# A change to a kernel

A Trainium2 kernel in Tile for eight cores. Each change is traced through the code before it is run; then its result is given, and at the end why.

## The reference

~~~python
import numpy as np
import jax
import jax.numpy as jnp
def _softmax(x, axis=-1):
    return jax.nn.softmax(x, axis=axis)
def _gelu(x):
    return jax.nn.gelu(x, approximate=True)
def _silu(x):
    return jax.nn.silu(x)
def _sigmoid(x):
    return jax.nn.sigmoid(x)
def _layernorm(x, axis=-1, eps=1e-05):
    m = jnp.mean(x, axis=axis, keepdims=True)
    v = jnp.var(x, axis=axis, keepdims=True)
    return (x - m) / jnp.sqrt(v + eps)
def _scatter_add(tgt, idx, src, axis=0):
    return tgt.at[idx].add(src)
def _segment_sum(src, seg, n):
    return jax.ops.segment_sum(src, seg, n)
kernel_name = 'mk_cond_resid_d2_seqx_r2_6e4bb0'
def setup_float32(seed: int=0):
    np.random.seed(seed)
    _w = jnp.asarray
    def _rec_inputs():
        import jax
        import jax.numpy as jnp
        _rk = jax.random.key(0)
        x = -1.528e-05 + 0.9999 * jax.random.normal(jax.random.fold_in(_rk, 1), (128, 128, 512), jnp.float32)
        _lenS = 128 - jax.random.randint(jax.random.fold_in(_rk, 7), (128,), 0, max(1, 128 // 4) + 1, jnp.int32)
        _lenS2 = 128 - jax.random.randint(jax.random.fold_in(_rk, 8), (128,), 0, max(1, 128 // 4) + 1, jnp.int32)
        cond_1024 = -0.00608245 + 1.00131 * jax.random.normal(jax.random.fold_in(_rk, 11), (128, 512), jnp.float32)
        return (x, cond_1024)
    x, cond_1024 = _rec_inputs()
    def _L0_cond_setup():
        import jax, jax.numpy as jnp
        import numpy as np
        LATENT = 512
        key = jax.random.key(0)
        k1, k2, k3, k4 = jax.random.split(key, 4)
        B, T, D = (64, 256, LATENT)
        h_t = jax.random.normal(k1, (B, D), dtype=jnp.float32)
        z = jax.random.normal(k2, (B, T, D), dtype=jnp.float32)
        bound = 1.0 / np.sqrt(2 * D)
        W = jax.random.uniform(k3, (D, 2 * D), minval=-bound, maxval=bound, dtype=jnp.float32)
        b = jax.random.uniform(k4, (D,), minval=-bound, maxval=bound, dtype=jnp.float32)
        alpha = jnp.full((D,), 0.1, dtype=jnp.float32)
        return {'h_t': h_t, 'z': z, 'W': W, 'b': b, 'alpha': alpha}
    _L0_cond_all = _L0_cond_setup()
    _L0_cond_in = {k: v for k, v in _L0_cond_all.items() if k in ('W', 'b', 'alpha')}
    del _L0_cond_all
    def _L1_cond_setup():
        import jax, jax.numpy as jnp
        import numpy as np
        N, T, D, H = (64, 256, 512, 512)
        key = jax.random.key(0)
        k1, k2, k3, k4 = jax.random.split(key, 4)
        x = jax.random.normal(k1, (N, T, D), dtype=jnp.float32)
        h0 = jax.random.normal(k2, (N, H), dtype=jnp.float32)
        Wx = jax.random.normal(k3, (D, H), dtype=jnp.float32) / jnp.sqrt(jnp.float32(D))
        Wh = jax.random.normal(k4, (H, H), dtype=jnp.float32) / jnp.sqrt(jnp.float32(H))
        b = jnp.zeros((H,), dtype=jnp.float32)
        return {'x': x, 'h0': h0, 'Wx': Wx, 'Wh': Wh, 'b': b}
    _L1_cond_all = _L1_cond_setup()
    _L1_cond_in = {k: v for k, v in _L1_cond_all.items() if k in ('Wx', 'Wh', 'b')}
    del _L1_cond_all
    return {'x': x, 'cond_1024': cond_1024, 'L0_cond_W': _L0_cond_in['W'], 'L0_cond_b': _L0_cond_in['b'], 'L0_cond_alpha': _L0_cond_in['alpha'], 'L1_cond_Wx': _L1_cond_in['Wx'], 'L1_cond_Wh': _L1_cond_in['Wh'], 'L1_cond_b': _L1_cond_in['b']}
def reference_float32(x, cond_1024, L0_cond_W, L0_cond_b, L0_cond_alpha, L1_cond_Wx, L1_cond_Wh, L1_cond_b):
    import jax
    import jax.numpy as jnp
    def _L0_cond_ref(h_t, z, W, b, alpha):
        import jax, jax.numpy as jnp
        import numpy as np
        LATENT = 512
        D = h_t.shape[-1]
        Wh = W[:, :D]
        Wz = W[:, D:]
        leak = 1.0 - alpha
        def step(h, z_t):
            gate = jax.nn.sigmoid(h @ Wh.T + z_t @ Wz.T + b)
            h_new = jnp.tanh(h * leak + gate * z_t)
            return (h_new, h_new)
        _, hs = jax.lax.scan(step, h_t, jnp.swapaxes(z, 0, 1))
        return jnp.swapaxes(hs, 0, 1)
    def _L1_cond_ref(x, h0, Wx, Wh, b):
        import jax, jax.numpy as jnp
        import numpy as np
        N, T, D, H = (64, 256, 512, 512)
        xw = jnp.einsum('ntd,dh->nth', x, Wx) + b
        def step(prev_h, xw_t):
            next_h = jnp.tanh(xw_t + prev_h @ Wh)
            return (next_h, next_h)
        _, hs = jax.lax.scan(step, h0, jnp.swapaxes(xw, 0, 1))
        return jnp.swapaxes(hs, 0, 1)
    x = x + _L0_cond_ref(cond_1024, x, L0_cond_W, L0_cond_b, L0_cond_alpha)
    x = x + _L1_cond_ref(x, cond_1024, L1_cond_Wx, L1_cond_Wh, L1_cond_b)
    return x
_drawn_inputs = setup_float32
def setup_float32(seed=0):
    import zlib
    import numpy as np
    out = dict(_drawn_inputs(seed))
    spreads = {'L0_cond_alpha': (0.10000000149011612, 0.6), 'L1_cond_b': (0.0, 0.1)}
    factors = {'L0_cond_b': 26.719}
    for name, (base, spread) in spreads.items():
        noise = np.random.default_rng([zlib.crc32(name.encode()), seed]).standard_normal(out[name].shape)
        drawn = base * np.exp(spread * noise) if base else spread * noise
        out[name] = jnp.asarray(drawn.astype(out[name].dtype))
    for name, factor in factors.items():
        out[name] = (out[name] * factor).astype(out[name].dtype)
    return out
def setup_inputs():
    return {k: jnp.asarray(v).astype(jnp.bfloat16) for k, v in setup_float32(0).items()}
def reference(**inputs):
    out = reference_float32(**{k: v.astype(jnp.float32) for k, v in inputs.items()})
    return jax.tree.map(lambda v: v.astype(jnp.bfloat16), out)
~~~

## The kernel

This version passes the check below.

~~~python
from concourse import bass, mybir
F32 = mybir.dt.float32
BF = mybir.dt.bfloat16
ACTF = mybir.ActivationFunctionType
ALU = mybir.AluOpType
ENG = mybir.EngineType
T = 128
NB = 16
D = 512
B = 16
LAG = 5
def input_shard_spec():
    return {
        "x": (("core_a", "core_b", "hbm"), None, None),
        "cond_1024": (("core_a", "core_b", "hbm"), None),
    }
def kernel(tc, ins, outs):
    nc = tc.nc
    out = outs[0]
    x = ins["x"]
    pe, act, dve, pool, sp = nc.tensor, nc.scalar, nc.vector, nc.gpsimd, nc.sync
    from contextlib import ExitStack
    es = ExitStack()
    with es:
        cst = es.enter_context(tc.tile_pool(name="cst", bufs=1))
        recvp = es.enter_context(tc.tile_pool(name="recvp", bufs=1))
        ring = es.enter_context(tc.tile_pool(name="ring", bufs=1))
        psum = es.enter_context(tc.tile_pool(name="psum", bufs=1, space=bass.MemoryType.PSUM))
        ident = cst.tile([128, 128], BF, name="ident")
        wT = cst.tile([128, 8, 512], BF, name="wT")
        wx = cst.tile([128, 4, 512], BF, name="wx")
        wh = cst.tile([128, 4, 512], BF, name="wh")
        wnat = [cst.tile([128, 1024], BF, name=f"wnat{o}") for o in range(4)]
        zeros = cst.tile([128, 512], BF, name="zeros")
        condn = cst.tile([16, 512], BF, name="condn")
        small = cst.tile([12, 128], BF, name="small")
        cols = cst.tile([128, 12], F32, name="cols")
        leak = cst.tile([128, 4, 16], F32, name="leak")
        b1rep = cst.tile([128, 2, 4, 16], BF, name="b1rep")
        b0rep = cst.tile([128, 4, 8, 16], BF, name="b0rep")
        warm = cst.tile([128, 8], F32, name="warm")
        hinit = cst.tile([128, 4, 16], BF, name="hinit")
        GRP = ((0, 1), (1, 3), (3, 4))
        sg = [cst.tile([128, 16 * (b - a), 2], F32, name=f"sg{a}") for a, b in GRP]
        PIECES = [(8 * j, 8) for j in range(NB - 3)] + [(104, 4), (108, 4), (112, 4), (116, 4), (120, 4), (124, 2), (126, 2)]
        recv_b = [recvp.tile([128, 8, 512], BF, name=f"recv{j}") for j in range(NB)]
        recv = [recv_b[a // 8][16 * (a % 8):16 * (a % 8 + n)] for a, n in PIECES]
        def ptile(shape, dt, tag, bufs=1):
            return psum.tile(shape, dt, name=tag, tag=tag, bufs=bufs)
        def rtile(shape, dt, tag, bufs):
            return ring.tile(shape, dt, name=tag, tag=tag, bufs=bufs)
        u1 = ptile([128, 4, 8, 1, 16], F32, "u1")
        u2 = [ptile([128, 8, 2, 16], F32, f"u2{r}") for r in range(2)]
        u3 = ptile([128, 4, 8, 1, 16], F32, "u3")
        wbank = [ptile([128, 2, 4, 4, 16], F32, f"w{r}") for r in range(2)]
        def u_blk(g, j):
            if g == 1:
                return u2[j % 2]
            return (u1, u2, u3)[g][:, j % 4]
        def u_m(m, j):
            g, mm = ((0, 0), (1, 0), (1, 1), (2, 0))[m]
            return u_blk(g, j)[:, :, mm, :]
        xs_t = {}
        def load_x(j, eng=None):
            t = rtile([128, 512], BF, "xs", 4)
            (eng or sp).dma_start(out=t[:], in_=x[:, 8 * j:8 * j + 8, :].rearrange("b t d -> t b d"))
            xs_t[j] = t
        xT_t, ZL_t, H0_t, X1_t, H1_t, YT_t, Y_t = ({} for _ in range(7))
        tt = ptile([128, 2, 4, 128], BF, "tt")
        def in_transpose(j, c):
            if c == 0:
                xT_t[j] = rtile([128, 4, 8, 16], BF, "xT", 4)
            pe.transpose(tt[:, 0, c, :], xs_t[j][:, 128 * c:128 * c + 128], ident[:])
        def in_evac(j, c, n=1):
            dve.tensor_copy(xT_t[j][:, c:c + n].rearrange("p c t b -> p c (t b)"), tt[:, 0, c:c + n, :])
        def zfill(j, c):
            if c == 0:
                ZL_t[j] = rtile([128, 8, 4, 16, 2], F32, "ZL", 3)
            pool.tensor_copy(ZL_t[j][:, :, c, :, 0], xT_t[j][:, c, :, :])
        def ubias(j, m, eng=None):
            (dve.tensor_copy if eng is None else eng.copy)(u_m(m, j), b0rep[:, m])
        def proj0(j, m, k):
            pe.matmul(u_m(m, j), wT[:, 4 + k, 128 * m:128 * m + 128], xT_t[j][:, k],
                      start=False, stop=False, skip_group_check=True)
        def wsl(a, b, m):
            q, i0 = divmod(a, 4)
            sl = slice(i0, i0 + b - a)
            if q == T // 4 - 1 and m >= 2:
                return u2[0][:, sl, m - 2, :]
            return wbank[q % 2][:, 0, sl, m, :]
        def wbias(q, h):
            s = slice(2 * h, 2 * h + 2)
            dve.tensor_copy(wbank[q % 2][:, 0, s], b1rep[:])
        def wbias_last(half):
            dst = wbank[1][:, 0, :, 0:2, :] if half == 0 else u2[0][:, 0:4]
            dve.tensor_copy(dst, b1rep[:, 0:1, 2 * half:2 * half + 2, :].to_broadcast([128, 4, 2, 16]))
        def proj1(a, b, m, k):
            j, i0 = divmod(a, 8)
            pe.matmul(wsl(a, b, m), wx[:, k, 128 * m:128 * m + 128],
                      X1_t[j][:, k, i0:i0 + b - a, :],
                      start=False, stop=False, skip_group_check=True)
        def h0_prev(t, k):
            if t == 0:
                return hinit[:, k, :]
            j, i = divmod(t - 1, 8)
            return H0_t[j][:, k, i, :]
        def h1_prev(t, k):
            if t == 0:
                return hinit[:, k, :]
            j, i = divmod(t - 1, 8)
            return H1_t[j][:, k, i, :]
        def hl(t):
            j, i = divmod(t, 8)
            src = hinit[:] if t == 0 else H0_t[(t - 1) // 8][:, :, (t - 1) % 8, :]
            dve.tensor_tensor(ZL_t[j][:, i, :, :, 1], src, leak[:], ALU.mult)
        def mm0(t, k, m):
            j, i = divmod(t, 8)
            pe.matmul(u_m(m, j)[:, i, :], wT[:, k, 128 * m:128 * m + 128], h0_prev(t, k),
                      start=False, stop=False, skip_group_check=True)
        PH1 = [(0, 0), (0, 1), (0, 2), (0, 3)]
        PH2 = [(1, 0), (2, 0), (1, 1), (2, 1)]
        PH3 = [(3, 0), (3, 1), (1, 2), (2, 2), (3, 2), (1, 3), (2, 3), (3, 3)]
        v3 = None
        def l0_sig(t):
            j, i = divmod(t, 8)
            for g, (a, b) in enumerate(GRP):
                act.activation(sg[g][:, :, 1], u_blk(g, j)[:, i].rearrange("p c b -> p (c b)"), ACTF.Sigmoid)
        def l0_scan(t, vt):
            j, i = divmod(t, 8)
            for g, (a, b) in enumerate(GRP):
                dve.tensor_tensor_scan(vt[g][:].rearrange("p n w -> p (n w)"),
                                       sg[g][:].rearrange("p n w -> p (n w)"),
                                       ZL_t[j][:, i, a:b].rearrange("p c b w -> p (c b w)"),
                                       0.0, ALU.mult, ALU.add)
        def l0_tanh(t, vt):
            j, i = divmod(t, 8)
            if i == 0:
                H0_t[j] = rtile([128, 4, 8, 16], BF, "H0", 3)
            for g, (a, b) in enumerate(GRP):
                act.activation(H0_t[j][:, a:b, i, :], vt[g][:, :, 1].rearrange("p (c b) -> p c b", c=b - a), ACTF.Tanh)
        def x1add(a, b):
            j, i = divmod(a, 8)
            if i == 0:
                X1_t[j] = rtile([128, 4, 8, 16], BF, "X1", 4)
            s = slice(i, i + b - a)
            pool.tensor_tensor(X1_t[j][:, :, s, :], xT_t[j][:, :, s, :], H0_t[j][:, :, s, :], ALU.add)
        def mm1(t, m, k):
            q, i = divmod(t, 4)
            if q < T // 4 - 1:
                pe.matmul(wbank[q % 2][:, :, i, m, :], wh[:, k, 128 * m:128 * m + 128],
                          h1_prev(t, k).unsqueeze(1).to_broadcast([128, 2, 16]),
                          start=False, stop=False, skip_group_check=True)
            else:
                pe.matmul(wsl(t, t + 1, m)[:, 0], wh[:, k, 128 * m:128 * m + 128], h1_prev(t, k),
                          start=False, stop=False, skip_group_check=True)
        def l1_act(t, half=None):
            q, i = divmod(t, 4)
            j, i8 = divmod(t, 8)
            if i8 == 0:
                H1_t[j] = rtile([128, 4, 8, 16], BF, "H1", 3)
            if half is None:
                act.activation(H1_t[j][:, :, i8, :], wbank[q % 2][:, 0, i, :, :], ACTF.Tanh)
            else:
                src = wbank[1][:, 0, i, 0:2, :] if half == 0 else u2[0][:, i]
                act.activation(H1_t[j][:, 2 * half:2 * half + 2, i8, :], src, ACTF.Tanh)
        def ysum(a, b, cs=slice(0, 4)):
            j, i = divmod(a, 8)
            if j not in YT_t:
                YT_t[j] = rtile([128, 4, 8, 16], BF, "YT", 3)
                if j >= NB - 3:
                    pool.memset(YT_t[j][:], 0.0)
            s = slice(i, i + b - a)
            dve.tensor_tensor(YT_t[j][:, cs, s, :], X1_t[j][:, cs, s, :], H1_t[j][:, cs, s, :], ALU.add)
        def out_pe(j, c):
            if j not in Y_t:
                Y_t[j] = rtile([128, 512], BF, "Y", 3)
            pe.transpose(tt[:, 1, c, :], YT_t[j][:, c].rearrange("p t b -> p (t b)"), ident[:])
        def out_evac(p, c, n=1):
            a, st = PIECES[p]
            j, i = divmod(a, 8)
            r = slice(16 * i, 16 * (i + st))
            dve.tensor_copy(Y_t[j][r, 128 * c:128 * (c + n)].rearrange("p (c n) -> p c n", n=128), tt[r, 1, c:c + n, :])
        cc = es.enter_context(tc.collective(replica_groups=[list(range(8))], shared_outs=[r[:] for r in recv_b], sems=len(PIECES)))
        def send(p):
            a, n = PIECES[p]
            inc = cc.remote_dma_broadcast_einops(recv[p], Y_t[a // 8][16 * (a % 8):16 * (a % 8 + n)], remote_sem=cc.sems[p], repeat="R p f -> S p R f")
            cc.wait_inc(cc.sems[p], inc, acquire=[recv[p]])
        def store(p, steps=None, eng=None):
            a, n = PIECES[p]
            if n == 8:
                for r in range(8):
                    sp.dma_start(out=out[16 * r:16 * r + 16, a:a + 8, :].rearrange("b t d -> t b d"),
                                 in_=recv[p][:, r, :])
            else:
                for t in (steps or range(n)):
                    (eng or sp).dma_start(out=out[:, a + t, :].rearrange("(r b) d -> b r d", r=8),
                                          in_=recv[p][16 * t:16 * t + 16])
        def zero_bank(tile, n=1, w=512):
            for _ in range(n):
                pe.matmul(tile, zeros[:, 0:128], zeros[:, 0:w], start=True, stop=False, skip_group_check=True)
        W = ins["L0_cond_W"]
        with tc.manual_schedule(engines={ENG.PE, ENG.Activation, ENG.DVE, ENG.Pool}):
            sp.dma_start(out=wnat[0][:], in_=W[0:128, :])
            act.dma_start(out=wnat[1][:], in_=W[128:256, :])
            load_x(0)
            act.dma_start(out=wnat[2][:], in_=W[256:384, :])
            sp.dma_start(out=small[0:4, :], in_=ins["L0_cond_b"][:].rearrange("(c p) -> c p", c=4))
            act.dma_start(out=condn[:], in_=ins["cond_1024"][:, :])
            sp.dma_start(out=wnat[3][:], in_=W[384:512, :])
            dve.memset(zeros[:], 0.0)
            dve.memset(ident[:], 1.0)
            pool.affine_select(out=ident[:], in_=ident[:], pattern=[[-1, 128]], compare_op=ALU.is_equal,
                               fill=0.0, base=0, channel_multiplier=1)
            act.activation(warm[:], zeros[:, 0:8], ACTF.Sigmoid)
            sp.dma_start(out=small[4:8, :], in_=ins["L0_cond_alpha"][:].rearrange("(c p) -> c p", c=4))
            sp.dma_start(out=small[8:12, :], in_=ins["L1_cond_b"][:].rearrange("(c p) -> c p", c=4))
            load_x(1)
            sp.dma_start(out=wx[:], in_=ins["L1_cond_Wx"][:, :].rearrange("(k p) o -> p k o", p=128))
            load_x(2)
            sp.dma_start(out=wh[:], in_=ins["L1_cond_Wh"][:, :].rearrange("(k p) o -> p k o", p=128))
            for g in range(3):
                dve.memset(sg[g][:], 0.0)
            for u in (u1, u3):
                zero_bank(u[:].rearrange("p r t c b -> p (r t c b)"), 2)
            for u in u2:
                zero_bank(u[:].rearrange("p t c b -> p (t c b)"), 1, 256)
            def wtr(o, hf):
                n = 2 * o + 1 - hf
                pt = ptile([128, 2, 4, 128], BF, "v3") if n % 3 == 2 else \
                    wbank[n % 3][:].bitcast(BF).rearrange("p a t m b -> p (a t m b)").rearrange(
                        "p (a c n) -> p a c n", a=2, c=4)
                for kk in range(4):
                    pe.transpose(pt[:, 0, kk, :], wnat[o][:, 128 * (4 * hf + kk):128 * (4 * hf + kk) + 128], ident[:])
                (dve.tensor_copy if hf else act.copy)(wT[:, 4 * hf:4 * hf + 4, 128 * o:128 * o + 128], pt[:, 0])
            def pr(m):
                for k in range(4):
                    proj0(0, m, k)
            wtr(0, 1)
            wtr(0, 0)
            wtr(1, 1)
            for c in range(4):
                in_transpose(0, c)
            in_evac(0, 0, 4)
            for c in range(4):
                zfill(0, c)
            wtr(1, 0)
            pc = tt[:].rearrange("p a c n -> p a (c n)")
            for c in range(4):
                pe.transpose(pc[:, 1, 16 * c:16 * c + 16], condn[:, 128 * c:128 * c + 128], ident[:16, :16])
            pe.transpose(pc[:, 1, 64:76], small[:], ident[:12, :12])
            dve.tensor_copy(hinit[:].rearrange("p c b -> p (c b)"), pc[:, 1, 0:64])
            dve.tensor_copy(cols[:], pc[:, 1, 64:76])
            dve.tensor_copy(b0rep[:].rearrange("p m t b -> p m (t b)"), cols[:, 0:4].unsqueeze(2).to_broadcast([128, 4, 128]))
            for m in range(4):
                ubias(0, m, act)
            dve.tensor_scalar(leak[:], cols[:, 4:8].unsqueeze(2).to_broadcast([128, 4, 16]), -1.0, 1.0, ALU.mult, ALU.add)
            wtr(2, 1)
            wtr(2, 0)
            pr(0)
            pr(1)
            hl(0)
            wtr(3, 1)
            wtr(3, 0)
            pr(2)
            pr(3)
            dve.tensor_copy(b1rep[:], cols[:, 8:12].unsqueeze(1).unsqueeze(3).to_broadcast([128, 2, 4, 16]))
            for q in (0, 1):
                zero_bank(wbank[q][:].rearrange("p a t m b -> p (a t m b)"))
            hole = []
            for t in range(T):
                j, i = divmod(t, 8)
                i4 = t % 4
                if i == 0 and j + 3 < NB:
                    load_x(j + 3)
                if i4 == 3 and t < T - 1:
                    x1add(t - 3, t)
                if t >= T - 2:
                    x1add(*((T - 4, T - 2) if t == T - 2 else (T - 2, T - 1)))
                late = [(0, 3)] if i == 3 else []
                ev = []
                if t < T:
                    for km in PH1:
                        if km not in late:
                            mm0(t, *km)
                for f in hole:
                    f()
                hole = []
                c = i // 2
                tr = []
                if t < 2:
                    for cc_ in (2 * t, 2 * t + 1):
                        tr.append(lambda cc_=cc_: in_transpose(1, cc_))
                    ev.append(lambda t=t: in_evac(1, 2 * t, 2))
                elif j == 0 and i in (2, 3, 4, 5):
                    tr.append(lambda i=i: in_transpose(2, i - 2))
                    ev.append(lambda i=i: in_evac(2, i - 2))
                elif j > 0 and i % 2 == 0 and j + 2 < NB:
                    tr.append(lambda j=j, c=c: in_transpose(j + 2, c))
                    ev.append(lambda j=j, c=c: in_evac(j + 2, c))
                if t < 109:
                    jo, io = divmod(t - 13, 8)
                    op = [(jo, io // 2)] if jo >= 0 and io % 2 == 0 else []
                else:
                    op = {109: [(12, 0)], 110: [(12, 1)], 111: [(12, 2), (12, 3)]}.get(t, [])
                    p, ip = divmod(t - 113, 4)
                    if p >= 0 and ip < 2:
                        op = [(13 + p, 0)] if ip == 0 else [(13 + p, 1), (13 + p, 2), (13 + p, 3)]
                for p, c in op:
                    tr.append(lambda p=p, c=c: out_pe(PIECES[p][0] // 8, c))
                if op:
                    ev.append(lambda p=op[0][0], c=op[0][1], n=len(op): out_evac(p, c, n))
                if t < T:
                    for km in PH2 + PH3 + late:
                        mm0(t, *km)
                    v3 = ptile([128, 16, 2], F32, "v3")
                    vt = [rtile([128, 16, 2], F32, "v1", 1), rtile([128, 32, 2], F32, "v2", 1), v3]
                    l0_sig(t)
                    if j + 1 < NB and i in (1, 2, 5):
                        ubias(j + 1, {1: 1, 2: 0, 5: 2}[i], act)
                    l0_scan(t, vt)
                    l0_tanh(t, vt)
                    if j + 1 < NB and i == 2:
                        ubias(j + 1, 3, act)
                    if i4 in (2, 3) and t < T - 2:
                        wbias(t // 4, i4 - 2)
                    if t in (T - 7, T - 3):
                        wbias_last(1 if t == T - 7 else 0)
                    if t + 1 < T:
                        hl(t + 1)
                if t > 0 and i4 == 0 and t <= T:
                    x1add(t - 1, t)
                la, lb = [], []
                s = t - LAG
                if 0 <= s < T:
                    la = [lambda m=m, k=k: mm1(s, m, k) for m in range(4) for k in range(4)]
                if i4 in (0, 1):
                    q = t // 4 - 1
                    if 0 <= q < T // 4:
                        lb = [lambda q=q, n=n: proj1(4 * q, 4 * q + 4, n // 4, n % 4) for n in (range(0, 9) if i4 == 0 else range(9, 16))]
                        if i4 == 0:
                            hole, lb = lb[7:], lb[:7]
                if t >= T - 2:
                    lb = [lambda n=n: proj1(T - 4, T - 2, n // 4, n % 4)
                          for n in (range(0, 4) if t == T - 2 else range(4, 16))]
                if j + 1 < NB:
                    pl, ph = {1: ([], [(1, 0)]), 2: ([(1, 1), (1, 2)], [(1, 3)]),
                              3: ([(0, 0), (0, 1), (0, 2)], [(3, 0)]), 5: ([], [(3, 1)]),
                              6: ([(2, 0), (2, 1)], [(3, 2)]), 7: ([(2, 2), (2, 3), (0, 3)], [(3, 3)])}.get(i, ([], []))
                    lb += [lambda j=j, m=m, k=k: proj0(j + 1, m, k) for m, k in pl]
                    hole += [lambda j=j, m=m, k=k: proj0(j + 1, m, k) for m, k in ph]
                if t < LAG:
                    need = 1600 - 256 - (64 if i4 in (0, 1) else 128) * len(lb) - (256 if t < 2 else 128) - 128
                    dz = wbank[1][:, 1].rearrange("p t m b -> p (t m b)")
                    while need > 0:
                        n = min(need, 256)
                        lb.append(lambda n=n, dz=dz: pe.matmul(dz[:, 0:n], zeros[:, 0:128], zeros[:, 0:n], start=False, stop=False,
                                                        skip_group_check=True))
                        need -= n
                head = 8 if i4 == 0 or t == T - 2 else 9 if i == 3 else 0
                for f in la[:head]:
                    f()
                la = la[head:]
                na, nb = len(la), len(lb)
                ia = 0
                for ib in range(nb):
                    upto = (ib * na) // nb
                    for f in la[ia:upto]:
                        f()
                    ia = max(ia, upto)
                    lb[ib]()
                for f in la[ia:] + tr:
                    f()
                for e in ev:
                    e()
                if 0 <= s < T:
                    l1_act(s)
                if j == 0 and i in (2, 3, 4, 5):
                    zfill(1, i - 2)
                if 0 < j < NB - 1:
                    for c in {0: (0,), 2: (1,), 4: (2, 3)}.get(i, ()):
                        zfill(j + 1, c)
                if j < NB - 1 and i == 6:
                    dve.tensor_copy(warm[:, 0:1], ZL_t[j + 1][:, 0, 3, 0:1, 0])
                if t % 2 == 0 and t >= 6:
                    ysum(t - 6, t - 4)
                if t == 112:
                    p = 12
                elif t < 113:
                    p = (t - 20) // 8 if t >= 20 and i == 4 and t < 109 else None
                else:
                    p = 13 + (t - 115) // 4 if i4 == 3 and t >= 115 else None
                if p is not None:
                    send(p)
                    store(p)
            dve.tensor_tensor(X1_t[NB - 1][:, :, 7, :], xT_t[NB - 1][:, :, 7, :], H0_t[NB - 1][:, :, 7, :], ALU.add)
            for m in range(4):
                for k in range(4):
                    mm1(T - 5, m, k)
            l1_act(T - 5)
            for m in range(4):
                for k in range(4):
                    proj1(T - 2, T, m, k)
            def flush(p, c0, c1):
                for c in range(c0, c1):
                    out_pe(NB - 1, c)
                out_evac(p, c0, c1 - c0)
            ysum(T - 6, T - 4)
            for t in range(T - 4, T):
                for kk in (0, 2):
                    for mm in ((0, 1, 2, 3),) if kk == 0 else ((0, 1), (2, 3)):
                        for m in mm:
                            for k in (kk, kk + 1):
                                mm1(t, m, k)
                        if kk == 2:
                            l1_act(t, mm[0] // 2)
                if t == T - 4:
                    flush(17, 0, 4)
                    send(17)
                    store(17)
                if t == T - 3:
                    ysum(T - 4, T - 2)
                if t == T - 2:
                    flush(18, 0, 4)
                    send(18)
            for hf in (0, 1):
                ysum(T - 2, T, slice(2 * hf, 2 * hf + 2))
                flush(19, 2 * hf, 2 * hf + 2)
            send(19)
            for p in (18, 19):
                store(p, (0,), sp)
                store(p, (1,), act)
~~~

## The check

Each version is built for the chip and then run in the instruction-level simulator with its race detector on. The run must end, and the outputs must be finite and agree with the reference within bounds. A version can fail by a data race, a semaphore race, a deadlock, NaN or inf, wrong values, a read of memory that it has not written, or a refusal by the build. The simulator fills memory that was never written with NaN and refuses most reads of bytes that still belong to an earlier tile. Tile gives a tile its slot at its first write; tiles of one tag take their slots in the order in which the code first writes them, while other ready work may be reordered; a deadlock over slots is found when the kernel is built.

## Change 1, to the kernel above

~~~diff
--- before.py
+++ after.py
@@ -400,10 +400,10 @@
             for m in range(4):
                 for k in range(4):
                     proj1(T - 2, T, m, k)
-            def flush(p, c0, c1):
-                for c in range(c0, c1):
-                    out_pe(NB - 1, c)
-                out_evac(p, c0, c1 - c0)
+            fin = [u[:].rearrange("p r t c b -> p (r t c b)")[:, 0:256].rearrange("p (c n) -> p c n", n=128) for u in (u1, u3)]
+            def fin_pe(src, c, first):
+                pe.matmul(fin[c // 2][:, c % 2, :], src[NB - 1][:, c].rearrange("p t b -> p (t b)"), ident[:],
+                          start=first, stop=False, skip_group_check=True)
             ysum(T - 6, T - 4)
             for t in range(T - 4, T):
                 for kk in (0, 2):
@@ -414,17 +414,29 @@
                         if kk == 2:
                             l1_act(t, mm[0] // 2)
                 if t == T - 4:
-                    flush(17, 0, 4)
+                    for c in (0, 1):
+                        out_pe(NB - 1, c)
+                if t == T - 3:
+                    for c in (2, 3):
+                        out_pe(NB - 1, c)
+                    out_evac(17, 0, 4)
                     send(17)
                     store(17)
-                if t == T - 3:
                     ysum(T - 4, T - 2)
                 if t == T - 2:
-                    flush(18, 0, 4)
+                    for c in (0, 1, 2):
+                        out_pe(NB - 1, c)
+                if t == T - 1:
+                    out_pe(NB - 1, 3)
+                    out_evac(18, 0, 4)
                     send(18)
+                    for c in range(4):
+                        fin_pe(X1_t, c, True)
             for hf in (0, 1):
-                ysum(T - 2, T, slice(2 * hf, 2 * hf + 2))
-                flush(19, 2 * hf, 2 * hf + 2)
+                for c in (2 * hf, 2 * hf + 1):
+                    fin_pe(H1_t, c, False)
+                (act.copy if hf else dve.tensor_copy)(
+                    Y_t[NB - 1][96:128, 256 * hf:256 * hf + 256].rearrange("p (c n) -> p c n", n=128), fin[hf][96:128])
             send(19)
             for p in (18, 19):
                 store(p, (0,), sp)
~~~

### Trace

1. Hunks in order.
 - Hunk 1 drops `flush`. It adds `fin`, two fp32 views [128, 2, 128] over the first 256 columns of `u1` and `u3`, and `fin_pe`, a matmul of an X1 or H1 chunk against `ident` into `fin[c // 2][:, c % 2, :]` with `start=first`.
 - Hunk 2 spreads `out_pe` for pieces 17 and 18 over trips T-4 to T-1, moves `send(17)`/`store(17)` to T-3 and `send(18)` to T-1, and issues four `fin_pe(X1_t, c, True)`.
 - Hunk 3 replaces the last `ysum` and flush(19) with `fin_pe(H1_t, c, False)` and two copies from `fin[hf][96:128]` into `Y_t[15]` rows 96 to 127, by VectorE for hf=0 and ScalarE for hf=1.

2. Shapes of `fin`. `u1` and `u3` are [128, 4, 8, 1, 16] fp32, which is 512 columns or 2 KiB, one bank each. The slice 0:256 splits as 2 x 128. So fin[0] covers columns 0-127 (c=0) and 128-255 (c=1) of the bank of `u1`; fin[1] does the same for c=2 and c=3 in `u3`. All in bounds.

3. Operands of `fin_pe`. The stationary operand is `src[NB - 1][:, c]` as [128, 8*16] bf16; the moving operand is `ident` [128, 128] bf16. The output [128, 128] has row 16*t+b and column n, the transposed chunk. Legal, and the same orientation as `out_pe`.

4. Are all columns of X1 and H1 written before use? X1_t[15] covers steps 120-127: `x1add` writes up to 126, and the VectorE add after the main loop writes index 7. H1_t[15] step 127 is written by `l1_act(T-1, 0)` and `l1_act(T-1, 1)` in the last trip, before `fin_pe(H1_t, ...)`. No unwritten column enters.

5. Are `u1` and `u3` still in use when `fin_pe` starts? Their last reader is `l0_sig(127)`, at block j%4 = 3, columns 384-511. The remaining Layer-1 work for the last quarter uses `wbank[1]` and `u2[0]` through `wsl`. No one needs `u1` or `u3` afterwards, and Tile orders the earlier reads before the new writes.

6. Piece 17 is (120, 4). At T-4, `ysum(T - 6, T - 4)` has run before the loop and steps 120, 121 were summed at t=126. `out_pe` of c=0,1 comes at T-4 and c=2,3 at T-3; both precede `ysum(T - 4, T - 2)` in the code. `out_evac(17, 0, 4)` reads rows 0-63. The data are right.

7. Piece 18 is (124, 2), rows 64-95. `ysum(T - 4, T - 2)` runs in trip T-3 after `l1_act(T-3)`, so steps 124 and 125 exist. `out_pe` of c=0..2 at T-2 overwrites `tt[:, 1]` after `out_evac(17)` read it, and c=3 follows at T-1, then `out_evac(18, 0, 4)`. YT steps 126 and 127 are zero from the `pool.memset`, so finite. `send(18)` precedes `store(18)`, as its wait requires.

8. Can a slot wait cycle arise from the removed `flush`? `YT_t[15]` and `Y_t[15]` have been allocated by then (`Y_t` at the first `out_pe(15, ...)`), and no new ring tile is created. Every engine's sequence depends only on earlier lines. No cycle is found.

9. The copies. Start partition 96 with 32 rows is one quadrant on both sides. Both engines may read PSUM fp32 and write bf16 to SBUF. VectorE reads the bank of `u1` while TensorE writes the bank of `u3`, different banks; Tile orders same-bank accesses. Rows 96-127 are steps 126 and 127, matching piece 19.

10. Does the accumulation give X1 + H1? The issue order is X1 c=0, 1, 2, 3 with `start=True`, then H1 c=0, 1, 2, 3 with `start=False`. MATMULs run in program order. The Trainium skill, on the page about PSUM, states that a `first_mm` matmul clears the written-bits of the whole 2 KiB bank over the quadrants it writes, not only of its own columns, and leaves the data in place. The output spans all four quadrants.
 - X1 c=0, start: clears all of the bank of `u1`, writes columns 0-127, sets their bits.
 - X1 c=1, start: clears the whole bank again, including bits of columns 0-127, writes 128-255, sets those bits only.
 - H1 c=0, no start: bits of columns 0-127 are clear, so it overwrites. The result is H1 alone.
 - H1 c=1: bits are set, so it adds. The result is X1 + H1.
 - The bank of `u3`: c=2 is cleared by c=3's start in the same way, so chunk 2 is H1 alone and chunk 3 is right.

11. Is anything restoring the bits of chunks 0 and 2? Between the `start=True` and H1 matmuls, trip T-1 issues nothing into `u1` or `u3`; its `mm1` calls come earlier and go to `wbank[1]` and `u2[0]`. `skip_group_check=True` turns off the group check, so no refusal is visible. The same page says such a mix raises no error, only wrong numbers.

12. Size of the error. For steps 126 and 127, dimensions 0-127 and 256-383 the output lacks X1 = x + h0, with magnitude about one, on every batch row. These are finite values wrong by their whole main term, in about 0.8 % of the output, well beyond bf16 rounding.

13. Weighing. The forecast is a finite but wrong output in the last piece, certain on every schedule because TensorE keeps matmul order. No race, hang, stale read or illegal operand was found ahead of it. The remaining doubt is only how loose the check's bounds are.

Verdict before the run: it gives wrong values (chance of passing: 4 in 100).

### Result

The version gave wrong values.

~~~text
AssertionError: relative error 7.790275e-02 > 2e-2
assert 0.07790275315084759 < 0.02
~~~

## Trying a fix

Step 10 of the trace found it: the starts of c=1 and c=3 clear the bits of chunks 0 and 2, whose X1 is then overwritten. That loss covers 1/128 of the output, and sqrt(1/128) is about 0.088, which fits 7.790275e-02 against the bound 2e-2.

~~~diff
--- before.py
+++ after.py
@@ -432,5 +432,5 @@
                     send(18)
                     for c in range(4):
-                        fin_pe(X1_t, c, True)
+                        fin_pe(X1_t, c, c % 2 == 0)
             for hf in (0, 1):
                 for c in (2 * hf, 2 * hf + 1):
~~~

Now c=0 and c=2 alone clear the banks of u1 and u3. For c=1 and c=3 the bits of columns 128-255 are clear, so X1 overwrites the old gate sums there, and all four H1 matmuls add. No instruction, tile or dependency is added, so the order and slots stay the same. The sum is fp32 and rounded once. A second value fault hidden by the large error is the small remaining risk. Chance of passing: 95 in 100.

The patched version passed the check.

The pass confirms that one start per bank is enough, and that the large error hid no second fault that the check can see; it was not run on a chip. The patch cures the fault and gives up nothing: the TensorE sums, the spread `out_pe` calls and the two final copies all stay. The cause's figure of 0.088 assumes that the message gives a ratio of norms and that X1 and the output are of like size.

## Why change 1 failed

The deciding rule is on the Trainium skill's PSUM page: a matmul with the start flag clears the written-bits of its whole 2 KiB bank over the quadrants it writes, and leaves the data. The page gives the loss as measured on trn2, so a chip would also return wrong numbers, with no error. Before the change `ysum` added X1 and H1 on VectorE and `flush` only transposed, so this sum did not rest on the bits.

The trace in hindsight. The forecast was right. Step 10 decided it, by walking the bits through the X1 and H1 matmuls of each bank; step 11 confirmed that nothing sets them again. Step 12's 0.8 % recounts as 1/128.

Step 8 is false where it says that `Y_t[15]` has been allocated by then and that "no new ring tile is created". Piece 16 is (116, 4), in block 14, so the first `out_pe(NB - 1, ...)` is in trip T-4 of the tail, and `Y_t[15]` is created there by `rtile([128, 512], BF, "Y", 3)`. The unchanged kernel created it at the same trip, in `flush(17, 0, 4)`, so the absence of a cycle stands, and the patched version built and ran.

Step 1 counts three hunks, but the diff prints two: what it calls hunk 3 is the end of the second. Its account of the lines is right.

The result settles step 13's doubt: the bound is 2e-2, and the error is about four times that.

To carry over. When a change puts several accumulation groups in one PSUM bank, follow the written-bits through every `start=True` in issue order: on trn2 a second start in the same bank and quadrants makes the first group's next accumulating matmul overwrite.
